# A change to a kernel

A Trainium2 kernel in raw Bass. Each change is traced through the code before it is run; then its result is given, and at the end why.

## The inputs

The reference program's inputs, by name, type and shape:

~~~text
L0_attn_a_hidden_states: float32 [2, 1024, 256]
L0_attn_a_Wq: float32 [256, 256]
L0_attn_a_bq: float32 [256]
L0_attn_a_Wk: float32 [256, 256]
L0_attn_a_bk: float32 [256]
L0_attn_a_Wv: float32 [256, 256]
L0_attn_a_bv: float32 [256]
L0_attn_a_Wo: float32 [256, 256]
L0_attn_a_bo: float32 [256]
L0_attn_b_wq: float32 [256, 256]
L0_attn_b_wk: float32 [256, 64]
L0_attn_b_wv: float32 [256, 64]
L0_attn_b_wo: float32 [256, 256]
L0_ffn_w_gate: float32 [256, 1024]
L0_ffn_w_up: float32 [256, 1024]
L0_ffn_w_down: float32 [1024, 256]
~~~

## The kernel

This version passes the check below. Parts that the changes do not touch are left out, as marked.

~~~python
from contextlib import ExitStack
import concourse.bass as bass
from concourse import mybir
F32 = mybir.dt.float32
BF16 = mybir.dt.bfloat16
ALU = mybir.AluOpType
ACT = mybir.ActivationFunctionType
AX = mybir.AxisListType
P = 128
BATCH, SEQ, D = 2, 1024, 256
TOKENS = BATCH * SEQ
TILES = TOKENS // P
BT = SEQ // P
DK = D // P
HEADS, HD = 32, 8
KV_HEADS = 8
WINDOW = 128
MASK = -10000000000.0
SCALE = 1.0 / float(HD) ** 0.5
EPS = 1e-5
INNER = 1024
BANK = 512
HALF = SEQ // BANK
GH = 4
GPB = HEADS // GH
GROUPS = BATCH * GPB
PARTS = 3
BLOCKS = 6
RUNS = ((0, 3), (3, 2), (5, 1))
ROWS = HD * BLOCKS
PAR = 64
UNITS = HALF * BT
CHUNKS = GH * BT
CPH = CHUNKS // HALF
LAG = 2
TILE_AT = 10
SHIFT = 3
TURN = 5
LEAD = CHUNKS - 2 * SHIFT
PRING = 4
CH = TOKENS // BANK
CT = BANK // P
BAND_AT = 7 * P
AREA = 23552
TWO_ONES = (1.0019378662109375, -1.0058441162109375)
VW = 32
def masked_blocks(unit):
    qh, kt = divmod(unit, BT)
    return [(kind, kt + kind - qh * (BANK // P)) for kind in (0, 1)
            if kt + kind < BT and (kt + kind) // (BANK // P) == qh]
def chunk_of(c):
    qh, r = divmod(c, CPH)
    head, qt = divmod(r, BT // HALF)
    return qh, head, qt
EVENTS = GH * UNITS + 2 * HALF
POOL_BANKS = (6, 0, 1, 7)
def freed_by(a, g):
    return EVENTS * (GROUPS * a + g)
def exp_event(a, g, u, head, ahead=True):
    start = isinstance(g, int) and g == 0 and u < LAG
    return freed_by(a, g) + GH * u + head + start + (u >= LAG) + (u >= BT + LAG) + (u >= TURN) + (
        u >= BT + TURN and ahead)
def turn_event(a, g, qh):
    if qh:
        return freed_by(a, g) + GH * TURN + 1
    if isinstance(g, int) and g == 0:
        return freed_by(a, 0)
    return freed_by(a, g) - EVENTS + GH * (BT + TURN) + 3
def ctx_event(a, g, qh):
    if qh == 0:
        return freed_by(a, g) + GH * (BT + LAG) + 2
    if isinstance(g, int) and g == GROUPS - 1:
        return freed_by(a, GROUPS) - 1
    return freed_by(a, g) + EVENTS + GH * LAG
# ... lines 75 to 78 left out
        last = g == GROUPS - 1
# ... lines 80 to 95 left out
    bank, needs = {}, {}
# ... lines 97 to 105 left out
BANK_OF, NEEDS = share_banks()
MASKED_UNITS = [u for u in range(UNITS) if masked_blocks(u)]
MPG = len(MASKED_UNITS)
def hybrid_kernel(nc, x_in, wq_a, bq_a, wk_a, bk_a, wv_a, bv_a, wo_a, bo_a,
                  wq_b, wk_b, wv_b, wo_b, w_gate, w_up, w_down, out):
    ctx = ExitStack()
    with ctx:
        def sb(name, shape, dt=F32):
            return ctx.enter_context(nc.sbuf_tensor(name, shape, dt))
        def sem(name):
            return ctx.enter_context(nc.semaphore(name))
        def dram(name, shape, dt):
            return nc.dram_tensor(name, shape, dt, kind="Internal").ap()
# ... lines 119 to 123 left out
        ctx_rows = [dram(f"ctx_rows{a}", (GROUPS, GH, VW, SEQ), F32) for a in range(2)]
        inv_rows = [dram(f"inv_rows{a}", (BATCH, HEADS, SEQ), F32) for a in range(2)]
        x = sb("x", [P, TILES, D])
        xn = sb("xn", [P, BT, D])
# ... lines 128 to 138 left out
        wkv_b = [sb(f"wkv_b{i}", [P, DK, KV_HEADS * HD]) for i in range(2)]
        wg = sb("wg", [P, DK, INNER])
        wu = sb("wu", [P, DK, INNER])
        wd = sb("wd", [P, INNER // P, D])
        bqk = sb("bqk", [P, 2, DK])
        bv_rows = sb("bv_rows", [P, D])
# ... lines 145 to 153 left out
        mT = sb("mT", [CPH * PARTS, HALF, P], BF16)
        sums = sb("sums", [P, BATCH, 2 * P])
        isums = sb("isums", [P, BATCH, 2 * P])
        area = sb("area", [P, AREA])
        def carve(at, shape, dt):
            n = 1
            for size in shape:
                n *= size
            end = at + n * (4 if dt == F32 else 2) // 4
            assert end <= AREA, end
            v = area[:, at:end]
            if dt != F32:
                v = v.bitcast(dt)
            names = "abcd"[:len(shape)]
            return v.rearrange("p (" + " ".join(names) + ") -> p " + " ".join(names),
                               **dict(zip(names, shape))), end
# ... lines 170 to 181 left out
        q_max_end = at
        hid, at = carve(0, [2, INNER // P, BANK], F32)
        gated, at = carve(at, [2, BANK], F32)
        mag, at = carve(at, [4, BANK], F32)
# ... lines 186 to 207 left out
        def xn_of(k, c):
            return xn_b if k == 2 and c >= 2 else xn
        psum = ctx.enter_context(nc.psum_tensor("psum", [P, 8, BANK], F32))
# ... lines 211 to 219 left out
        mrow_stored = sem("mrow_stored")
# ... lines 221 to 230 left out
        proj_ready, hi_done, rest_done, mid_done, lo_done = (
            sem(s) for s in ("proj_ready", "hi_done", "rest_done", "mid_done", "lo_done"))
        v_ready, v_done = sem("v_ready"), sem("v_done")
        vaug_ready = sem("vaug_ready")
        max_ready, max_used = sem("max_ready"), sem("max_used")
        split_done, mparts_ready = sem("split_done"), sem("mparts_ready")
        mT_ready, bank_freed = sem("mT_ready"), sem("bank_freed")
        st_ready, masked, pv_done = (sem(s) for s in ("st_ready", "masked", "pv_done"))
        isums_ready, ctxn_ready, o_ready = sem("isums_ready"), sem("ctxn_ready"), sem("o_ready")
        mask_started, max_started = sem("mask_started"), sem("max_started")
        x_biased, x_attended, x_fed = sem("x_biased"), sem("x_attended"), sem("x_fed")
        gate_ready, up_ready, silu_done, hid_done, mag_done, wins_done, tally_done, tally2_done, sparse_done, down_ready = (
            sem(s) for s in ("gate_ready", "up_ready", "silu_done", "hid_done", "mag_done", "wins_done",
                             "tally_done", "tally2_done", "sparse_done", "down_ready"))
        QUARTERS = [
            [(0, 0, P), (1, 0, P), (0, 1, P), (1, 1, P)],
            [(0, 0, P), (1, 0, KV_HEADS * HD), (0, 1, P)],
        ]
        PCH = [2 * len(q) for q in QUARTERS]
        PBASE = [0, BATCH * PCH[0]]
        VCH = [BT // 2, 1]
        VBASE = [0, BATCH * VCH[0]]
        def v_bank(a, b, v):
            if a:
                return 7 if b else 4
            return 4 + v if b == 0 and v < V_EARLY else 6 + v % 2
        ORDER = [[(0, 0), (1, 0), (0, 1), (1, 1), (2, 0), (3, 0), (2, 1), (3, 1)],
                 [(0, 0), (1, 0), (2, 0), (0, 1), (1, 1), (2, 1)]]
        def proj_bank(a, b, i):
            if a == 1 and b == 0:
                return 6 + i % 2
            if a == 1:
                return (0, 1, 2, 0, 1, 0)[i]
            return i % 2 if b else i % 4
        def turned_banks(k, c):
            if k == 2 and c == 3:
                return (0, 1)
            if k % 2 and c == 3:
                return (4, 5)
            return (2, 3) if (k == 2 and c == 2) or (k % 2 and c == 0) else (6, 7)
        O_BANKS = [(2, 3), (4, 5), (6, 7), (6, 7)]
        SD = 16 * len(RUNS)
        NQ = [len(q) for q in QUARTERS]
        QBASE = [0, BATCH * NQ[0]]
        w_a = [[wqkvo[0], wqkvo[1], wqkvo[2], wqkvo[3]], [wqo_b[0], wkv_b[0], wkv_b[1], wqo_b[1]]]
        STACK_DMAS = 64
        V_EARLY = 2
        V_CHUNKS = [(1, 5, CPH + 1, CPH + 3, CPH + 5, CPH + 7), (CPH + 3, CPH + 5, CPH + 7, CPH + 8)]
        V_TILES = BT // len(V_CHUNKS[1])
        P_CHUNKS = [range(0, CPH, 2), range(CPH + 2, CPH + 8, 2)]
        P_FIRST = [0, HALF + 1]
        def in_feed(a, g, c):
            return a == 1 and isinstance(g, int) and g == 0 and c < CPH
        def max_bank(a, g, c):
            return 6 if in_feed(a, g, c) else 2 + 2 * (c % 2)
        def turn_bank(a, g, qh):
            return 6 if in_feed(a, g, CPH * qh) else BANK_OF["turn", g, qh]
        SLOT = [0, 1, 2, 3, 0, 1, 2, 3] + [4, 5, 9, 6, 7, 8]
        def stored(slot, pairs):
            return SD * SLOT[:pairs].count(slot)
        def loads(G, buf):
            return STACK_DMAS // 2 * (G - buf) + STACK_DMAS
        block = ctx.enter_context(nc.Block())
        @block.sync
        def _(sp):
            def load_x(c):
                b, half = divmod(c, HALF)
                sp.dma_start(x[:, c * CT:(c + 1) * CT, :],
                             x_in[b, half * BANK:(half + 1) * BANK].rearrange("(t p) d -> p t d", p=P)
                             ).then_inc(x_loaded[c], 16)
# ... lines 301 to 313 left out
            def load_weights_b():
                for w, src in zip((*wqo_b, *wkv_b), (wq_b, wo_b, wk_b, wv_b)):
                    sp.dma_start(w[:], src.rearrange("(k p) n -> p k n", p=P)).then_inc(w_loaded[1], 16)
            def load_dense_weights():
                for w, src in ((wg, w_gate), (wu, w_up)):
                    sp.dma_start(w[:], src.rearrange("(k p) n -> p k n", p=P)).then_inc(wf_loaded, 16)
                sp.dma_start(wd[:].rearrange("p (h r) n -> p h r n", h=2),
                             w_down.rearrange("(h p r) n -> p h r n", h=2, r=4)).then_inc(wf_loaded, 16)
            def store_rows(a, b, j, lo, hi, done):
# ... lines 323 to 325 left out
                for q_part, (blk, many) in enumerate(RUNS):
# ... lines 327 to 333 left out
                    else:
                        stacks = ((q_stacks, k_stacks), (q_stacks_b, None))[a][w]
                        dst = stacks[g0 + lo // (GH * HD):g0 + hi // (GH * HD), :, :, to, :].rearrange(
                            "g h d k t -> (g h d) k t")
                    sp.dma_start(dst, src).then_inc(done, 16)
            def split_whole(a, b, j):
                sp.wait_ge(lo_done, PBASE[a] + b * PCH[a] + ORDER[a].index((j, 1)) + 1)
            def store_stacks(a, b, quarters):
                for j in quarters:
# ... lines 343 to 358 left out
            def store_first_stacks():
                for j in range(2):
                    split_whole(0, 0, j)
                    store_rows(0, 0, j, 0, GH * HD, lead_stored)
                sp.wait_ge(lead_stored, 2 * SD)
                load_max_stack(0, 0, 0)
                for j in range(2):
                    store_rows(0, 0, j, GH * HD, P, stacks_stored[SLOT[j]])
# ... lines 367 to 381 left out
            def load_st_rows(a, g, buf):
                for par in range(2):
                    lo = PAR * par
                    qs = (q_stacks, q_stacks_b)[a]
                    sp.dma_start(q_st[lo:lo + ROWS, buf, :, :],
                                 qs[g, par::2].rearrange("a d k t -> (d k) a t")).then_inc(st_loaded[buf], 16)
                    if a == 0:
                        sp.dma_start(k_st[lo:lo + ROWS, buf, :, :],
                                     k_stacks[g, par::2].rearrange("a d k t -> (d k) a t")).then_inc(st_loaded[buf], 16)
                    else:
                        sp.dma_start(k_st[lo:lo + ROWS, buf, 0, :],
                                     k_stacks_b[g].rearrange("d k t -> (d k) t")).then_inc(st_loaded[buf], 16)
            def load_max_stack(a, g, buf):
                if not isinstance(g, int) or g >= 2 or a:
                    sp.wait_ge(max_ready, CHUNKS * (GROUPS * a + g - 1))
                load_max_rows(a, g, buf)
            def load_st_stack(a, g, buf):
                if not isinstance(g, int) or g >= 2 or a:
                    sp.wait_ge(st_ready, GH * UNITS * (GROUPS * a + g - 1))
                load_st_rows(a, g, buf)
            def move_max(a, g, buf, qh):
                n = HALF * (GROUPS * a + g) + qh
                sp.wait_ge(bank_freed, turn_event(a, g, qh) + 1)
                if not isinstance(g, int) or n >= 4:
                    sp.wait_ge(mrow_loaded, 32 * (n - 3))
# ... lines 407 to 414 left out
            def store_ctx(a, g, qh):
                sp.wait_ge(bank_freed, ctx_event(a, g, qh) + 1)
                sp.dma_start(ctx_rows[a][g, :, :, qh * BANK:(qh + 1) * BANK], ctx_sb[:, qh, :]).then_inc(ctx_stored, 16)
            def group(a, g, buf, first=False, ahead=2):
                if ahead >= 1:
                    load_st_stack(a, g + 1, 1 - buf)
                else:
                    store_inverses(a, 0)
                if not first:
                    store_ctx(a, g - 1, 1)
                move_max(a, g, buf, 1)
                if ahead == 2:
                    load_max_stack(a, g + 2, buf)
                elif ahead == 1:
                    sp.wait_ge(max_ready, CHUNKS * (GROUPS * a + g + 1))
                    for c in range(HALF):
                        load_ctx(a, c)
                else:
                    sp.wait_ge(max_ready, CHUNKS * GROUPS * (a + 1))
                    sp.wait_ge(inv_stored, 16 * (BATCH * a + 1))
                    for c in range(HALF):
                        load_inv(a, c)
                store_ctx(a, g, 0)
                if ahead >= 1:
                    move_max(a, g + 1, 1 - buf, 0)
            def stored_all(a, batches):
                n = QBASE[a] + batches * NQ[a]
                for i in sorted(set(SLOT[QBASE[a]:n])):
                    sp.wait_ge(stacks_stored[i], stored(i, n))
            def load_sums(a, b):
                sp.dma_start(sums[:, b, :],
                             ctx_rows[a][b * GPB:(b + 1) * GPB, :, HD, :].rearrange(
                                 "g i (s c) -> g i s c", c=2 * P)).then_inc(sums_loaded, 16)
            def store_inverses(a, b):
                sp.wait_ge(isums_ready, BATCH * a + b + 1)
                sp.dma_start(inv_rows[a][b].rearrange("h (s c) -> h s c", c=2 * P),
                             isums[:, b, :]).then_inc(inv_stored, 16)
            def load_ctx(a, c):
                b, qh = divmod(c, HALF)
                for m in range(DK):
                    g0 = b * GPB + m * (GPB // DK)
                    sp.dma_start(ctxn[:, c % 2, m, :],
                                 ctx_rows[a][g0:g0 + GPB // DK, :, 0:HD, qh * BANK:(qh + 1) * BANK]
                                 ).then_inc(ctx_loaded[c % 2], 16)
            def load_inv(a, c):
                b, qh = divmod(c, HALF)
                hs = HEADS // DK
                for m in range(DK):
                    sp.dma_start(inv[:, c % 2, m, :],
                                 inv_rows[a][b, m * hs:(m + 1) * hs, qh * BANK:(qh + 1) * BANK].rearrange(
                                     "h (o t) -> h o t", o=1).to_broadcast((hs, HD, BANK))
                                 ).then_inc(ctx_loaded[c % 2], 16)
            for a in range(2):
# ... lines 468 to 485 left out
                if a == 0:
                    load_weights_b()
                stored_all(a, BATCH)
                with sp.Fori(0, GPB // 2) as i:
                    group(a, 2 * i + 1, 1)
# ... lines 491 to 506 left out
                store_inverses(a, 1)
                sp.wait_ge(inv_stored, 16 * BATCH * (a + 1))
                for c in (HALF, HALF + 1):
                    sp.wait_ge(o_ready, 8 * a + 2 * (c - 1))
# ... lines 511 to 519 left out
        def _(pe):
            def norm_transpose(k, c):
                n = 4 * k + c
                if k == 2 and c == 1:
                    pe.wait_ge(rest_done, PBASE[1] + 3)
                if k == 2 and c == 2:
                    pe.wait_ge(hid_done, 32)
                if k % 2 and c == 3:
                    pe.wait_ge(x_fed, 8 * (k // 2) + 2)
                if k == 2 and c == 3:
                    pe.wait_ge(rest_done, PBASE[1] + PCH[1] + 3)
                for tp in range(2):
                    pe.wait_ge(ln_xn, CT * n + 2 * tp + 2)
                    if 2 * n + tp >= 2:
                        pe.wait_ge(ln_evac, 2 * n + tp - 1)
                    for t in range(2):
                        for d in range(DK):
                            mm = pe.transpose(psum[:, turned_banks(k, c)[tp], (t * DK + d) * P:(t * DK + d + 1) * P],
                                              xn_of(k, c)[:, c % 2 * CT + 2 * tp + t, d * P:(d + 1) * P], ident[:])
                    mm.then_inc(ln_tr, 1)
            def project_half(a, b, i):
                j, half = ORDER[a][i]
                w, m, rows = QUARTERS[a][j]
                n = PBASE[a] + b * PCH[a] + i
                if i == 0:
                    pe.wait_ge(w_loaded[1] if a else wqk_loaded, 64 if a else 32)
                pe.wait_ge(ln_evac, 2 * (4 * 2 * a + HALF * b + half) + 2)
                if a == 1 and b == 1 and i < 3:
                    pe.wait_ge(hid_done, 32)
                else:
                    behind = 4 if a == 0 and b == 0 else 2
                    if n >= behind:
                        pe.wait_ge(rest_done, n - behind + 1)
                for k in range(DK):
                    mm = pe.matmul(psum[0:rows, proj_bank(a, b, i), :], w_a[a][w][:, k, m * P:m * P + rows],
                                   xnT[:, k, b * SEQ + half * BANK:b * SEQ + (half + 1) * BANK],
                                   start=(k == 0), stop=(k == DK - 1))
                mm.then_inc(proj_ready, 1)
            def project_v(a, b, v, tiles=None):
                if a == 1:
                    pe.wait_ge(x_fed, 4 + 4 * b)
                elif b == 0 and v == 0:
                    pe.wait_ge(w_loaded[0], 32)
                elif b == 0 and v == V_EARLY:
                    pe.wait_ge(ln_evac, 8)
                width = (D, KV_HEADS * HD)[a]
                per = BANK // width
                n = VBASE[a] + b * VCH[a] + v
                if n >= 2:
                    pe.wait_ge(v_done, n - 1)
                for t in tiles or range(per):
                    tok = b * SEQ + (v * per + t) * P
                    for k in range(DK):
                        mm = pe.matmul(psum[:, v_bank(a, b, v), t * width:(t + 1) * width], xnT[:, k, tok:tok + P],
                                       w_a[a][2][:, k, :], start=(k == 0), stop=(k == DK - 1))
                if not tiles or tiles[-1] == per - 1:
                    mm.then_inc(v_ready, 1)
            def max_scores(a, g, buf, c):
                qh, head, qt = chunk_of(c)
                tile, n = qh * (BT // HALF) + qt, CHUNKS * (GROUPS * a + g) + c
                if c == 0:
                    pe.wait_ge(max_loaded[buf], loads(GROUPS * a + g, buf))
                    if in_feed(a, g, c):
                        pe.wait_ge(rest_done, PBASE[1] + PCH[1])
                if not isinstance(g, int) or n >= 2:
                    pe.wait_ge(max_used, n if in_feed(a, g, c) else n - 1)
                for half in (1, 0):
                    lo = PAR * half
                    mm = pe.matmul(psum[:, max_bank(a, g, c) + half, :],
                                   q_max[lo:lo + ROWS, buf, head, tile * P:(tile + 1) * P],
                                   k_max_b[lo:lo + ROWS, buf, :] if a else k_max[lo:lo + ROWS, buf, head, :],
                                   start=True, stop=True)
                mm.then_inc(max_ready, 1)
            def take_bank(a, *user):
                if NEEDS[user] is not None:
                    pe.wait_ge(bank_freed, freed_by(a, 0) + NEEDS[user] + 1)
                elif a:
                    pe.wait_ge(bank_freed, freed_by(a, 0))
            def turn_max(a, g, qh):
                n = HALF * (GROUPS * a + g) + qh
                pe.wait_ge(mparts_ready, n + 1)
                take_bank(a, "turn", g, qh)
                bank = psum[:, turn_bank(a, g, qh), :].bitcast(BF16)
                pe.transpose(bank[0:CPH * PARTS, 0:P], mparts[:, qh].rearrange("p a c i -> p (a c i)"),
                             ident_bf[:]).then_inc(mT_ready, 1)
            def scores(a, g, buf, u, head, ahead):
                qh, kt = divmod(u, BT)
                if head == 0 and u == 0:
                    pe.wait_ge(st_loaded[buf], loads(GROUPS * a + g, buf))
                if head == 0 and kt == 0:
                    pe.wait_ge(mrow_loaded, 32 * (HALF * (GROUPS * a + g) + qh + 1))
                take_bank(a, "exp", g, u, head)
                lo = PAR * (head % 2)
                pe.matmul(psum[:, BANK_OF["exp", g, u, head], :],
                          k_st[lo:lo + ROWS + PARTS, buf, 0 if a else head // 2, kt * P:(kt + 1) * P],
                          q_st[lo:lo + ROWS + PARTS, buf, head // 2, qh * BANK:(qh + 1) * BANK],
                          start=True, stop=True).then_inc(st_ready, 1)
            def times_v(a, g, buf, u, part, ahead):
                qh, kt = divmod(u, BT)
                if part == 0:
                    if a == 1 and u in MASKED_UNITS:
                        pe.wait_ge(masked, MPG * g + MASKED_UNITS.index(u) + 1)
                    else:
                        pe.wait_ge(bank_freed, exp_event(a, g, u, GH - 1, ahead) + 1)
                    if u == 0:
                        pe.wait_ge(vaug_ready, GROUPS * a + g + 1)
                    if kt == 0:
                        take_bank(a, "ctx", g, qh)
                cols = slice(part * BANK // 2, (part + 1) * BANK // 2)
                for head in range(GH):
                    mm = pe.matmul(psum[head * VW:(head + 1) * VW, BANK_OF["ctx", g, qh], cols], vaug[:, buf, kt, head, :],
                                   probs[:, u % PRING, head, cols], start=(kt == 0 and part == 0),
                                   stop=(kt == BT - 1), skip_group_check=True)
                if part == 1:
                    mm.then_inc(pv_done, 1)
            def group(a, g, buf, first=False, ahead=True):
                for u in range(UNITS):
                    if u == TURN:
                        turn_max(a, g, 1)
                    if u == BT + TURN and ahead:
                        turn_max(a, g + 1, 0)
                    if not ahead and TILE_AT <= u < TILE_AT + CT:
                        project_tile(a, u - TILE_AT)
                    v = (u - LAG) % UNITS
                    of = (a, g, buf, v) if u >= LAG else (a, g - 1, 1 - buf, v)
                    for step in range(2):
                        scores(a, g, buf, u, 2 * step, ahead)
                        c = LEAD + 2 * u + step
                        if c < CHUNKS:
                            max_scores(a, g, buf, c)
                        elif ahead:
                            max_scores(a, g + 1, 1 - buf, c - CHUNKS)
                        if u < LAG and first:
                            scores(a, g, buf, u, 2 * step + 1, ahead)
                        else:
                            scores(a, g, buf, u, 2 * step + 1, ahead)
                            times_v(*of, step, ahead or u < LAG)
            def project_tile(a, tile):
                c, t = divmod(tile, 4)
                pair = t // 2
                if t == 0:
                    pe.wait_ge(ctxn_ready, 4 * a + c + 1)
                if c == 3 and t % 2 == 0:
                    pe.wait_ge(x_attended, 8 * a + 4 + pair + 1)
                for m in range(DK):
                    mm = pe.matmul(psum[:, O_BANKS[c][pair], t % 2 * D:(t % 2 + 1) * D],
                                   ctxn[:, c % 2, m, t * P:(t + 1) * P], w_a[a][3][:, m, :],
                                   start=(m == 0), stop=(m == DK - 1))
                if t % 2:
                    mm.then_inc(o_ready, 1)
            def project_out(a, c):
                for t in range(4):
                    project_tile(a, 4 * c + t)
            def gate_up(f, c, h, leading=(), rows=range(4)):
                pe.wait_ge(ln_evac, 2 * (4 * (2 * f + 1) + c) + 2)
                for r in rows:
                    n = 32 * f + 8 * c + 4 * h + r
                    cols = slice(h * 4 * P + r, (h + 1) * 4 * P, 4)
                    for w, base, done in ((wg, 0, gate_ready), (wu, 2, up_ready)):
                        if n >= 2:
                            pe.wait_ge(hid_done, n - 1)
                        for k in range(DK):
                            mm = pe.matmul(psum[:, base + r % 2, :], w[:, k, cols],
                                           xnT[:, k, c * BANK:(c + 1) * BANK], start=(k == 0), stop=(k == DK - 1))
                        mm.then_inc(done, 1)
                    if leading:
                        max_scores(1, 0, 0, leading[r])
            def down(f, c, first=0, last=INNER // P - 1, leading=()):
                half = INNER // P // 2
                pe.wait_ge(sparse_done, 8 * f + 2 * c + last // half + 1)
                if f == 0 and c == 2 and first == 0:
                    pe.wait_ge(v_done, VBASE[1] + VCH[1])
                if c == 1:
                    pe.wait_ge(ln_evac, 2 * (4 * (2 * f + 1) + 3) + 2)
                for pair in range(2):
                    if c and first == 0:
                        pe.wait_ge(x_fed, 8 * f + 2 * (c - 1) + pair + 1)
                    for t in range(2):
                        tok = (2 * pair + t) * P
                        to = psum[:, 4 + pair, t * D:(t + 1) * D]
                        for i in range(first, last + 1):
                            mm = pe.matmul(to, hid[:, c % 2, i, tok:tok + P], wd[:, i, :],
                                           start=(i == 0 and (c < 3 or t == 0)), stop=(i == INNER // P - 1),
                                           skip_group_check=(c == 3))
                        if t == 1 and last == INNER // P - 1:
                            mm.then_inc(down_ready, 1)
                        if leading:
                            max_scores(1, 0, 0, leading[2 * pair + t])
            def attend(a):
                if a == 0:
                    pe.wait_ge(rest_done, PCH[0])
                else:
                    pe.wait_ge(ln_evac, 2 * (4 * 2 + 2) + 2)
                    pe.wait_ge(rest_done, PBASE[1] + PCH[1] + 3)
                    pe.wait_ge(x_fed, 8)
                for c in range(CPH * a, LEAD):
                    if a == 1 and c == CPH + 1:
                        norm_transpose(2, 3)
                        turn_max(a, 0, 0)
                    if c in P_CHUNKS[a]:
                        project_half(a, 1, P_FIRST[a] + P_CHUNKS[a].index(c))
                    if c in V_CHUNKS[a]:
                        v = V_CHUNKS[a].index(c)
                        if a:
                            project_v(a, 1, 0, tiles=range(V_TILES * v, V_TILES * (v + 1)))
                        else:
                            project_v(a, *divmod(V_EARLY + v, VCH[0]))
                    if a == 0 and c == 1:
                        pe.wait_ge(v_done, V_EARLY)
                    if a == 0 and c == CPH + 3:
                        pe.wait_ge(rest_done, BATCH * PCH[a])
                        turn_max(a, 0, 0)
                    max_scores(a, 0, 0, c)
                pe.wait_ge(rest_done, PBASE[a] + BATCH * PCH[a])
                pe.wait_ge(v_done, VBASE[a] + BATCH * VCH[a])
                group(a, 0, 0, first=True)
                for i in range(0, (GROUPS - 2) // 2):
                    group(a, 2 * i + 1, 1)
                    group(a, 2 * i + 2, 0)
                group(a, GROUPS - 1, 1, ahead=False)
                for u in range(UNITS - LAG, UNITS):
                    for part in range(2):
                        times_v(a, GROUPS - 1, 1, u, part, False)
            pe.wait_ge(const_ready, 1)
            for c in range(HALF):
                norm_transpose(0, c)
                project_half(0, 0, 2 * c)
                project_half(0, 0, 2 * c + 1)
            norm_transpose(0, 2)
            for i in range(4, PCH[0]):
                project_half(0, 0, i)
            norm_transpose(0, 3)
            for v in range(V_EARLY):
                project_v(0, 0, v)
            for a in range(2):
                attend(a)
# ... lines 756 to 759 left out
                gate_up(a, 0, 0)
                pe.wait_ge(bank_freed, freed_by(a, GROUPS))
                norm_transpose(2 * a + 1, 1)
                gate_up(a, 0, 1)
                pe.wait_ge(ln_evac, 2 * (4 * (2 * a + 1) + 1) + 2)
                project_out(a, 2)
                gate_up(a, 1, 0)
                project_out(a, 3)
                down(a, 0)
                gate_up(a, 1, 1)
                norm_transpose(2 * a + 1, 2)
                norm_transpose(2 * a + 1, 3)
                gate_up(a, 2, 0)
                if a == 0:
                    norm_transpose(2, 0)
                    down(a, 1)
                    for i in range(3):
                        project_half(1, 0, i)
                    gate_up(a, 2, 1, rows=range(3))
                    norm_transpose(2, 1)
                    gate_up(a, 2, 1, rows=range(3, 4))
                    for i in range(3, PCH[1]):
                        project_half(1, 0, i)
                    project_v(1, 0, 0)
                    gate_up(a, 3, 0)
                    down(a, 2, leading=range(0, 4))
                    gate_up(a, 3, 1, leading=range(4, 8))
                    down(a, 3, last=INNER // P // 2 - 1, leading=range(8, 12))
                    norm_transpose(2, 2)
                    for i in range(3):
                        project_half(1, 1, i)
                    down(a, 3, first=INNER // P // 2, leading=range(12, 16))
                else:
                    down(a, 1)
                    gate_up(a, 2, 1)
                    gate_up(a, 3, 0)
                    gate_up(a, 3, 1)
                    down(a, 2)
                    down(a, 3, last=INNER // P // 2 - 1)
                    down(a, 3, first=INNER // P // 2)
        @block.scalar
        def _(act):
            def norm(k, c):
                n, lo = 4 * k + c, c % 2 * CT
                act.wait_ge(ln_mv, n + 1)
                if n == 0:
                    act.wait_ge(const_ready, 1)
                act.activation(std[:, lo:lo + CT], mv[:, lo:lo + CT, 1], ACT.Sqrt, bias=eps[:]).then_inc(ln_sd, 1)
            def copy_transposed(k, c):
                n = 4 * k + c
                for tp in range(2):
                    act.wait_ge(ln_tr, 2 * n + tp + 1)
                    act.copy(xnT[:, :, (c * CT + 2 * tp) * P:(c * CT + 2 * tp + 2) * P].rearrange(
                        "p d (t c) -> p d t c", t=2),
                        psum[:, turned_banks(k, c)[tp], :].rearrange("p (t d c) -> p d t c", t=2, d=DK)
                    ).then_inc(ln_evac, 1)
            def high(a, b, i):
                j, half = ORDER[a][i]
                w, m, rows = QUARTERS[a][j]
                n, s = PBASE[a] + b * PCH[a] + i, QBASE[a] + b * NQ[a] + j
                if SLOT[s] in SLOT[:s] and half == 0:
                    act.wait_ge(stacks_stored[SLOT[s]], stored(SLOT[s], s))
# ... lines 822 to 836 left out
            def middle(a, b, i):
                j, half = ORDER[a][i]
                w, m, rows = QUARTERS[a][j]
                n, s = PBASE[a] + b * PCH[a] + i, QBASE[a] + b * NQ[a] + j
                act.wait_ge(rest_done, n + 1)
                act.copy(parts[SLOT[s]][0:rows, 1, half * BANK:(half + 1) * BANK],
                         resid[a][n % 2][0:rows, :]).then_inc(mid_done, 1)
            def split_step(a, b, i):
                if i < PCH[a]:
                    high(a, b, i)
                if i:
                    middle(a, b, i - 1)
            def exps(a, g, u, ahead, like):
                G = GROUPS * a + g
                if not isinstance(g, int) or UNITS * G + u >= PRING:
                    act.wait_ge(pv_done, UNITS * G + u - PRING + 1)
                for head in range(GH):
                    act.wait_ge(st_ready, GH * (UNITS * G + u) + head + 1)
                    act.activation(probs[:, u % PRING, head, :],
                                   psum[:, BANK_OF["exp", like, u, head], :], ACT.Exp,
                                   scale=SCALE).then_inc(bank_freed, 1)
            def copy_turned(a, g, qh, like):
                n = HALF * (GROUPS * a + g) + qh
                act.wait_ge(mT_ready, n + 1)
                if not isinstance(g, int) or n >= 2:
                    act.wait_ge(mrow_stored, 16 * (n - 1))
                bank = psum[:, turn_bank(a, like, qh), :].bitcast(BF16)
                act.copy(mT[:, qh, :], bank[0:CPH * PARTS, 0:P]).then_inc(bank_freed, 1)
            def copy_ctx(a, g, qh, like):
                n = HALF * (GROUPS * a + g) + qh
                act.wait_ge(pv_done, UNITS * (GROUPS * a + g) + (qh + 1) * BT)
                if not isinstance(g, int) or n >= 2:
                    act.wait_ge(ctx_stored, 16 * (n - 1))
                act.copy(ctx_sb[:, qh, :], psum[:, BANK_OF["ctx", like, qh], :]).then_inc(bank_freed, 1)
            def group(a, g, like, first=False, ahead=True):
                for u in range(UNITS):
                    if u == LAG and not first:
                        copy_ctx(a, g - 1, 1, like - 1)
                    if u == BT + LAG:
                        copy_ctx(a, g, 0, like)
                    if u == TURN:
                        copy_turned(a, g, 1, like)
                    if u == BT + TURN and ahead:
                        copy_turned(a, g + 1, 0, like + 1)
                    if first and a == 0 and 1 <= u <= 2:
                        stacks_out(0, (u + 1,))
                    if first and a == 1 and u == BT:
                        stacks_out(1, range(3))
                    exps(a, g, u, ahead, like)
            def silu_and_size(f, c, h, turned=None):
                if c == 0 and h == 0:
                    act.wait_ge(ctx_stored, 16 * HALF * GROUPS * (f + 1))
# ... lines 889 to 903 left out
            def stacks_out(a, quarters):
                n = QBASE[a] + BATCH * NQ[a]
                for i in sorted(SLOT[n - NQ[a] + j] for j in quarters):
                    act.wait_ge(stacks_stored[i], stored(i, n))
            def attend(a):
                if a == 0:
                    copy_turned(a, 0, 0, 0)
                    stacks_out(0, range(2))
                group(a, 0, 0, first=True)
                with act.Fori(0, (GROUPS - 2) // 2) as i:
                    group(a, 2 * i + 1, 1)
                    group(a, 2 * i + 2, 2)
                group(a, GROUPS - 1, GROUPS - 1, ahead=False)
                norm(2 * a + 1, 0)
                copy_ctx(a, GROUPS - 1, 1, GROUPS - 1)
# ... lines 919 to 976 left out
        def _(dve):
# ... lines 978 to 994 left out
            def scale(k, c):
                n, lo = 4 * k + c, c % 2 * CT
                dve.wait_ge(ln_sd, n + 1)
                if k == 2 and c == 2:
                    dve.wait_ge(stacks_stored[9], SD)
                dve.reciprocal(rstd[:, lo:lo + CT], std[:, lo:lo + CT]).then_inc(ln_rstd, 1)
                dve.wait_ge(ln_rstd, n + 1)
                for t in range(CT):
                    if n >= 2 and t % 2 == 0:
                        dve.wait_ge(ln_tr, 2 * (n - 2) + t // 2 + 1)
                    dve.tensor_scalar(xn_of(k, c)[:, lo + t, :], x[:, c * CT + t, :], mv[:, lo + t, 0:1],
                                      rstd[:, lo + t:lo + t + 1], ALU.subtract, ALU.mult).then_inc(ln_xn, 1)
            def norm(k, c):
                measure(k, c)
                scale(k, c)
            def copy_v(a, b, v):
                dve.wait_ge(v_ready, VBASE[a] + b * VCH[a] + v + 1)
                bank = psum[:, v_bank(a, b, v), :]
                if a == 0:
                    dve.tensor_tensor(
                        vsb[:, b * GPB:(b + 1) * GPB, 2 * v:2 * v + 2, :].rearrange("p g k c -> p k g c"),
                        bank.rearrange("p (k g c) -> p k g c", k=2, g=GPB),
                        bv_rows[:].rearrange("p (o g c) -> p o g c", o=1, g=GPB).to_broadcast((P, 2, GPB, GH * HD)),
                        ALU.add).then_inc(v_done, 1)
                else:
                    dve.tensor_copy(
                        vsb[:, b * GPB:(b + 1) * GPB, :, 0:HD].rearrange("p g k c -> p k g c"),
                        bank.rearrange("p (k g c) -> p k g c", k=BT, g=GPB)).then_inc(v_done, 1)
            def rest(a, b, i):
                j, half = ORDER[a][i]
# ... lines 1025 to 1037 left out
            def low(a, b, i):
                j, half = ORDER[a][i]
                w, m, rows = QUARTERS[a][j]
                n, s = PBASE[a] + b * PCH[a] + i, QBASE[a] + b * NQ[a] + j
                dve.wait_ge(mid_done, n + 1)
                dve.tensor_tensor(parts[SLOT[s]][0:rows, 2, half * BANK:(half + 1) * BANK],
                                  resid[a][n % 2][0:rows, :],
                                  parts[SLOT[s]][0:rows, 1, half * BANK:(half + 1) * BANK],
                                  ALU.subtract).then_inc(lo_done, 1)
            def split_step(a, b, i):
                if i < PCH[a]:
                    rest(a, b, i)
                if i and b == 0:
                    low(a, b, i - 1)
            def maxima(a, g, c):
                qh, head, qt = chunk_of(c)
                r = c % CPH
                G = GROUPS * a + g
# ... lines 1056 to 1070 left out
            def group(a, g):
                for c in range(CHUNKS):
                    maxima(a, g + 1, c)
            def invert_sums(a, b):
                dve.wait_ge(sums_loaded, 16 * (BATCH * a + b + 1))
                dve.reciprocal(isums[:, b, :], sums[:, b, :]).then_inc(isums_ready, 1)
            def divide_ctx(a, c):
                dve.wait_ge(ctx_loaded[c % 2], 64 * (2 * a + c // 2 + 1))
                dve.tensor_tensor(ctxn[:, c % 2], ctxn[:, c % 2], inv[:, c % 2], ALU.mult).then_inc(ctxn_ready, 1)
            def add_attention(a, c):
                for pair in range(2):
                    n = 2 * c + pair
                    dve.wait_ge(o_ready, 8 * a + n + 1)
                    xs = x[:, 2 * n:2 * n + 2, :].rearrange("p t d -> p (t d)")
                    dve.tensor_tensor(xs, psum[:, O_BANKS[c][pair], :], xs, ALU.add).then_inc(x_attended, 1)
            def gated_product(f, c, h, r):
                n = 4 * (8 * f + 2 * c + h) + r
                if c >= 2 and h == 0 and r == 0:
                    dve.wait_ge(down_ready, 8 * f + 2 * (c - 1))
                dve.wait_ge(up_ready, n + 1)
                dve.wait_ge(silu_done, n + 1)
                dve.tensor_tensor(hid[:, c % 2, 4 * h + r, :], psum[:, 2 + r % 2, :], gated[:, r % 2, :],
                                  ALU.mult).then_inc(hid_done, 1)
            def hidden(f, c, h, follower=None, begun=0, leading=(), between=(), splits=(), scaled=()):
                n0 = 8 * f + 2 * c + h
                for r in range(begun, 4):
# ... lines 1097 to 1139 left out
                for i in splits[2:]:
                    split_step(1, 0, i)
            def add_down(f, c, leading=()):
                for pair in range(2):
                    if leading:
                        maxima(1, 0, leading[2 * pair])
                    dve.wait_ge(down_ready, 8 * f + 2 * c + pair + 1)
                    xs = x[:, 4 * c + 2 * pair:4 * c + 2 * pair + 2, :]
                    dve.tensor_tensor(xs, psum[:, 4 + pair, :].rearrange("p (t d) -> p t d", t=2), xs,
                                      ALU.add).then_inc(x_fed, 1)
                    if leading[2 * pair + 1:]:
                        maxima(1, 0, leading[2 * pair + 1])
            def attend(a):
                for c in range(CPH * a, CHUNKS):
                    if a == 0 or c > CPH:
                        maxima(a, 0, c)
                    if c in P_CHUNKS[a] or c - 2 in P_CHUNKS[a]:
                        split_step(a, 1, P_FIRST[a] + (c - P_CHUNKS[a][0]) // 2)
                    if a and c == V_CHUNKS[a][-1]:
                        copy_v(a, 1, 0)
                    if a == 0 and c in V_CHUNKS[a]:
                        copy_v(a, *divmod(V_EARLY + V_CHUNKS[a].index(c), VCH[0]))
                group(a, 0)
                with dve.Fori(0, GPB // 2) as i:
                    group(a, 2 * i + 1)
                    group(a, 2 * i + 2)
                with dve.Fori(GPB // 2, (GROUPS - 2) // 2) as i:
                    group(a, 2 * i + 1)
                    group(a, 2 * i + 2)
                invert_sums(a, 0)
                divide_ctx(a, 0)
                divide_ctx(a, 1)
# ... lines 1172 to 1236 left out
        def _(pool):
# ... lines 1238 to 1245 left out
            def extend_v(a, g, buf):
                G = GROUPS * a + g
                if not isinstance(g, int) or g >= 2:
                    pool.wait_ge(pv_done, UNITS * (G - 1))
                if isinstance(g, int) and g < 2:
                    pool.wait_ge(v_done, VBASE[a] + (g + 1) * VCH[a])
                pool.wait_ge(vaug_set, a + 1)
                src = vsb[:, g, :, 0:(GH * HD, HD)[a]]
# ... lines 1254 to 1258 left out
            def low(a, b, i):
                j, half = ORDER[a][i]
                w, m, rows = QUARTERS[a][j]
                n, s = PBASE[a] + b * PCH[a] + i, QBASE[a] + b * NQ[a] + j
                pool.wait_ge(mid_done, n + 1)
                pool.tensor_tensor(parts[SLOT[s]][0:rows, 2, half * BANK:(half + 1) * BANK],
                                  resid[a][n % 2][0:rows, :],
                                  parts[SLOT[s]][0:rows, 1, half * BANK:(half + 1) * BANK],
                                  ALU.subtract).then_inc(lo_done, 1)
            def split_max(a, g, qh):
                G = GROUPS * a + g
# ... lines 1270 to 1273 left out
                def view(t):
                    return t[:, qh, :].rearrange("p (a i) -> p a i", a=2)
# ... lines 1276 to 1287 left out
            def mask_probs(a, g, u, ahead):
                pool.wait_ge(bank_freed, exp_event(a, g, u, GH - 1, ahead) + 1)
                pool.sem_inc(mask_started, 1)
                for kind, tile in masked_blocks(u):
                    v = probs[:, u % PRING, :, tile * P:(tile + 1) * P]
                    if kind == 0:
                        ins = pool.affine_select(out=v, in_=v, compare_op=ALU.is_ge, fill=0.0, base=0,
                                                 pattern=[[0, GH], [-1, P]], channel_multiplier=1)
                    else:
                        ins = pool.affine_select(out=v, in_=v, compare_op=ALU.is_gt, fill=0.0, base=0,
                                                 pattern=[[0, GH], [1, P]], channel_multiplier=-1)
                ins.then_inc(masked, 1)
            def group(a, g, buf, ahead=True):
                for u in range(UNITS):
                    if u == SHIFT:
                        split_max(a, g, 1)
                    if u == BT + SHIFT and ahead:
                        split_max(a, g + 1, 0)
                    if a == 1 and u in MASKED_UNITS:
                        mask_probs(a, g, u, ahead)
                    if u == 6 and ahead:
                        extend_v(a, g + 1, 1 - buf)
            def make_band():
                pool.memset(band[:], MASK).then_inc(const_step, 1)
                pool.wait_ge(const_step, 2)
                pool.affine_select(out=band[:], in_=band[:], compare_op=ALU.is_ge, fill=0.0, base=WINDOW - BAND_AT,
                                   pattern=[[1, 15 * P]], channel_multiplier=-1).then_inc(const_step, 1)
                pool.wait_ge(const_step, 3)
                pool.affine_select(out=band[:], in_=band[:], compare_op=ALU.is_gt, fill=0.0, base=BAND_AT,
                                   pattern=[[-1, 15 * P]], channel_multiplier=1).then_inc(const_step, 1)
            for a in range(2):
# ... lines 1319 to 1332 left out
                if a == 0:
                    split_max(a, 0, 0)
                    pool.wait_ge(bias_loaded, 64)
                    pool.wait_ge(ln_xn, BATCH * BT)
                    pool.tensor_tensor(x[:], x[:], bo_rows[:].rearrange("p (o d) -> p o d", o=1).to_broadcast(
                        (P, TILES, D)), ALU.add).then_inc(x_biased, 1)
# ... lines 1339 to 1345 left out
_INS = ["L0_attn_a_hidden_states", "L0_attn_a_Wq", "L0_attn_a_bq", "L0_attn_a_Wk", "L0_attn_a_bk", "L0_attn_a_Wv",
        "L0_attn_a_bv", "L0_attn_a_Wo", "L0_attn_a_bo", "L0_attn_b_wq", "L0_attn_b_wk", "L0_attn_b_wv",
        "L0_attn_b_wo", "L0_ffn_w_gate", "L0_ffn_w_up", "L0_ffn_w_down"]
_OUTS = [((2, 1024, 256), "float32")]
def kernel(**inputs):
# ... lines 1351 to 1356 left out
    for name in _INS:
        a = _np.ascontiguousarray(inputs[name])
        arrays[f"in_{name}_dram"] = a
        args.append(nc.dram_tensor(f"in_{name}_dram", a.shape, _mybir.dt.from_np(a.dtype), kind="ExternalInput").ap())
    for i, (shape, dtype) in enumerate(_OUTS):
        dt = _mybir.dt.from_np(_np.dtype(dtype))
        args.append(nc.dram_tensor(f"out_{i}_dram", shape, dt, kind="ExternalOutput").ap())
# ... lines 1364 to 1367 left out
~~~

## The check

Each version is built for the chip and then run in the instruction-level simulator with its race detector on. The run must end, and the outputs must be finite and agree with the reference within bounds. A version can fail by a data race, a semaphore race, a deadlock, NaN or inf, wrong values, a read of memory that it has not written, or a refusal by the build. The simulator fills memory that was never written with NaN and refuses most reads of bytes that still belong to an earlier tile. The race detector takes semaphore waits and drains, with what follows from them, as order. Queue order serves between TensorE's matmuls and transposes, except in the row-tile case below; on another engine it does not order a compute instruction's write after an earlier compute instruction's read, whatever the distance. It also counts as data races, when nothing orders them, two engines on one PSUM bank and 32-partition quadrant, reads included; two matmuls from different row tiles of one tiling mode into one bank and quadrant; and two Pool instructions in which different Q7 cores both read or both write the same 16 partitions, the cores being counted from each operand's start partition. A wait on an engine's compute instruction covers its earlier compute instructions. Most reads of SBUF or PSUM bytes last written under another tensor's name are refused, padding included.

## Change 1, to the kernel above

~~~diff
--- before.py
+++ after.py
@@ -252,7 +252,7 @@
         VBASE = [0, BATCH * VCH[0]]
         def v_bank(a, b, v):
             if a:
-                return 7 if b else 4
+                return 6 if b else 4
             return 4 + v if b == 0 and v < V_EARLY else 6 + v % 2
         ORDER = [[(0, 0), (1, 0), (0, 1), (1, 1), (2, 0), (3, 0), (2, 1), (3, 1)],
                  [(0, 0), (1, 0), (2, 0), (0, 1), (1, 1), (2, 1)]]
@@ -623,6 +623,8 @@
                         pe.wait_ge(bank_freed, exp_event(a, g, u, GH - 1, ahead) + 1)
                     if u == 0:
                         pe.wait_ge(vaug_ready, GROUPS * a + g + 1)
+                    if u == 0 and a == 1 and g == 0:
+                        pe.wait_ge(v_done, VBASE[a] + BATCH * VCH[a])
                     if kt == 0:
                         take_bank(a, "ctx", g, qh)
                 cols = slice(part * BANK // 2, (part + 1) * BANK // 2)
@@ -703,7 +705,7 @@
                                            skip_group_check=(c == 3))
                         if t == 1 and last == INNER // P - 1:
                             mm.then_inc(down_ready, 1)
-                        if leading:
+                        if leading and leading[2 * pair + t] is not None:
                             max_scores(1, 0, 0, leading[2 * pair + t])
             def attend(a):
                 if a == 0:
@@ -731,7 +733,8 @@
                         turn_max(a, 0, 0)
                     max_scores(a, 0, 0, c)
                 pe.wait_ge(rest_done, PBASE[a] + BATCH * PCH[a])
-                pe.wait_ge(v_done, VBASE[a] + BATCH * VCH[a])
+                if a == 0:
+                    pe.wait_ge(v_done, VBASE[a] + BATCH * VCH[a])
                 group(a, 0, 0, first=True)
                 for i in range(0, (GROUPS - 2) // 2):
                     group(a, 2 * i + 1, 1)
@@ -778,15 +781,18 @@
                     gate_up(a, 2, 1, rows=range(3))
                     norm_transpose(2, 1)
                     gate_up(a, 2, 1, rows=range(3, 4))
-                    for i in range(3, PCH[1]):
+                    for i in range(3, PCH[1] - 1):
                         project_half(1, 0, i)
                     project_v(1, 0, 0)
+                    project_half(1, 0, PCH[1] - 1)
                     gate_up(a, 3, 0)
                     down(a, 2, leading=range(0, 4))
                     gate_up(a, 3, 1, leading=range(4, 8))
-                    down(a, 3, last=INNER // P // 2 - 1, leading=range(8, 12))
+                    down(a, 3, last=INNER // P // 2 - 1, leading=(8, None, 9, 10))
                     norm_transpose(2, 2)
-                    for i in range(3):
+                    project_half(1, 1, 0)
+                    max_scores(1, 0, 0, 11)
+                    for i in range(1, 3):
                         project_half(1, 1, i)
                     down(a, 3, first=INNER // P // 2, leading=range(12, 16))
                 else:
~~~

### Trace

1. The hunks in order:
- `v_bank`: project_v(1,1,0) moves from PSUM bank 7 to bank 6.
- `times_v`: a `v_done` wait is added for a=1, g=0, u=0, part 0.
- `down`: a None entry in `leading` skips a `max_scores`.
- `attend`: the `v_done` wait before `group` stays only for a=0.
- Feed: project_half(1,0,5) moves behind project_v(1,0,0); leading becomes (8, None, 9, 10); max_scores 11 moves behind project_half(1,1,0). The buffers are banks 0, 4, 6 and 7; the semaphores are proj_ready, v_ready and max_ready.

2. Constants. CPH=16, CHUNKS=32, LEAD=26, UNITS=16, GROUPS=16, PCH=[8,6], PBASE=[0,16], VCH=[4,1], VBASE=[0,8]. V_CHUNKS[1]=(19,21,23,24), V_TILES=2, and P_CHUNKS[1]=18,20,22 with P_FIRST[1]=3. PE `attend(1)` runs c=16..25.

3. Does the swap of project_half(1,0,5) and project_v(1,0,0) block anything? The half has n=21 and waits rest_done ≥ 20, which is the rest of i=3. The V product has n=8 and waits v_done ≥ 7 and x_fed ≥ 4. Neither waits on the other's result. x_fed 4 precedes the normalised rows that norm_transpose(2,1) already used. Banks 7 and 4 are distinct. DVE may consume the two in either order without holding PE. Closed.

4. Does the None entry lose a chunk? The calls are 8 at slot 0, nothing at slot 1, 9 and 10 at slots 2 and 3, then 11, then 12..15. `if leading and leading[2 * pair + t] is not None` lets 8 through, and the tuple is indexed 0..3. max_ready rises in the same order. Each in-feed call waits max_used ≥ n, so banks 6 and 7 are free of the previous chunk's reads. Closed for count and banks.

5. Can moving chunk 11 make a cycle? PE now runs norm_transpose(2,2), which waits hid_done 32 and the ln_xn values, then project_half(1,1,0), which waits ln_evac 22 and hid_done 32, and only then max_scores 11. A cycle would need DVE to sit in maxima 11 before hid_done 32 or before scale(2,2). That DVE sequence lies in `hidden` and other left-out lines, so it is undecided and not counted as a fault.

6. The late `v_done` wait. Without the wait before `group`, can scores overwrite bank 6 before DVE copies V? DVE does `copy_v(a, 1, 0)` at c=24, after maxima 24 and before maxima 25. In unit 0 PE runs scores head 0, max_scores 26, head 1, head 2, max_scores 27, head 3. The call for chunk c waits max_used for chunks up to c-2, so chunk 27 waits for maxima 25. That wait also covers the earlier copy_v on DVE. Head 3 of unit 0 and everything after it is therefore safe on bank 6.

7. Which head first takes bank 6? `share_banks` is partly left out. `POOL_BANKS` is (6, 0, 1, 7) and the feed's turn uses 6. The printed lines do not prove which head takes bank 6 first. The added wait in times_v comes at u=2, ahead of the first use of vaug. vaug_ready already depends on extend_v, which waits v_done for g < 2. No fault is shown here.

8. What else uses bank 6 around project_v(1,1,0)? `max_bank` gives banks 6 and 7 for c < 16, and from c=16 on it gives 2 to 5. `turn_bank(1, 0, 0)` evaluates in_feed(1, 0, 0), which is true, so it returns 6. At c=17 PE issues `turn_max(a, 0, 0)`, which writes partitions 0..47 of bank 6. ACT's `copy_turned` reads them and increments bank_freed. At c=19 PE now writes V tiles 0 and 1 over all 128 partitions of bank 6. Before the change they went to bank 7.

9. Which PE wait between c=17 and c=19 covers ACT's read?
- c=17: max_scores waits max_used for chunks up to 15.
- c=18: project_half(1,1,3) has n=25. It waits rest_done ≥ 24, which attend's entry wait of 25 already met. It also waits ln_evac ≥ 24 for half 1.
- c=18: max_scores waits max_used for chunks up to 16.
- c=19: project_v waits x_fed ≥ 8 and v_done ≥ 8, both old.
- None waits on bank_freed past `freed_by(1, 0)`.

10. Can one of these cover copy_turned indirectly? rest(1,1,3) on DVE may follow ACT's high part, but DVE runs maxima 18 before it, and PE first waits for maxima 19 at max_scores 21. That is behind the V write at c=19. maxima 16 precedes DVE's attend loop, and no printed line ties it to the turn copy.

11. One candidate is left: ln_evac 24, the second half of copy_transposed(2,3) on ACT. It covers copy_turned only if ACT issues copy_turned first. ACT's order there is left out. PE produces the transposes of (2,3) first and the turn second, both at c=17. An ACT stream in production order has copy_transposed ahead of copy_turned, and then ln_evac 24 says nothing about the turn copy.

12. Severity. The Trainium skill's PSUM page states that a TensorE write and a ScalarE read of one bank and quadrant at once raise a collision, whatever the bytes. Quadrants 0 and 1 are shared here. The PE writes themselves are in queue order, so the exposed pair is ACT's read against PE's V matmul.

13. Weighing. The swap in the feed closes, and the moved v_done wait is carried by max_used 26. The chunk 11 move rests on unseen DVE order. The new bank for V falls on the turn's bank two chunks after the turn, with no printed wait on the copy that empties it. The forecast is an unordered PSUM access between ACT's copy_turned and PE's project_v in bank 6, subject to ACT's unseen order.

Verdict before the run: it fails with a data race (chance of passing: 36 in 100).

### Result

The version failed with a data race.

~~~text
PsumBankConflict: PSUM bank conflict (core 0): PE WRITE(psum) and the earlier Activation READ(psum) both use PSUM bank 6, partitions 0-31, and nothing orders them: the earlier instruction is Activation instruction #1238 and engine PE is only synchronized with Activation instructions through #1237.
Prior Instruction I-15819 : ACT TensorCopy wait:S[mrow_stored]>=496 out=[dt.bfloat16@mT_set:[[256, 48], [1, 128]]] in=[dt.bfloat16@psum_set+6144:[[8192, 48], [1, 128]]]  update:S[bank_freed]++1
Current Instruction I-7897 :  PE Matmult wait:S[v_done]>=8 out=[dt.float32@psum_set+3072:[[4096, 128], [1, 64]]] in=[dt.float32@wkv_b1_set:[[128, 128], [1, 64]], dt.float32@xnT_set+1024:[[4096, 128], [1, 128]]] start_tensor_calc=True stop_tensor_calc=False tile_size=(128, 128) tile_position=(0, 0) 
~~~

## Trying a fix

Steps 8 to 11 found this: the PE write waiting `v_done` >= 8 is `project_v(1, 1, 0)`, Activation #1238 (`mrow_stored` >= 496) is `copy_turned(1, 0, 0)`, and PE's order ends at #1237. The bank 6 choice needs a wait on `bank_freed` 1088 + 1.

~~~diff
--- before.py
+++ after.py
@@ -559,4 +559,6 @@
                 if a == 1:
                     pe.wait_ge(x_fed, 4 + 4 * b)
+                    if b:
+                        pe.wait_ge(bank_freed, turn_event(a, 0, 0) + 1)
                 elif b == 0 and v == 0:
                     pe.wait_ge(w_loaded[0], 32)
~~~

The wait for 1089 counts exactly the turn copy's increment, as `move_max` does. PE has issued that turn at c=17, and #1238 directly follows the Activation instruction PE already knows, so a cycle is unlikely. The remaining risk is a hidden fault: `share_banks` may give bank 6 to a head before head 3 of unit 0, ahead of the order that `max_scores` 27 supplies after `copy_v`. The printed pool order makes that less likely. Chance of passing: 84 in 100.

The patched version passed the check.

The run confirms that a wait on the turn copy's own increment ends the conflict, and that no cycle or later fault follows in the simulator; the patched version was not run on a chip. The patch cures the fault. It gives up the overlap of the first V tiles with that copy; at the later V chunks the wait already holds. The branch in `attend` that calls `project_v(a, 1, 0, ...)` would serve as well. How `share_banks` deals out bank 6 stays in left-out lines.

## Why change 1 failed

The deciding rule, from the check and the Trainium skill's PSUM page, is that two engines on one bank and quadrant need an order, reads included. The earlier kernel kept this V product in bank 7, away from the turn. On a chip the collision is possible whenever the two overlap: an error status and wrong reads, by that page; not run.

The trace in hindsight. The forecast was right. Steps 8 to 11 decided it, by the right cause, and their counts stand.

Step 13 claims more than it shows in "the moved v_done wait is carried by max_used 26": by step 6 that covers only head 3 of unit 0 and later; heads 0 to 2 rest on `BANK_OF`, left out.

Step 11 guessed ACT's unseen order, and the message bears it out. Step 5's cycle and step 7's bank order lie in left-out lines; the patched version keeps both arrangements and passes.

To carry over. When a matmul output moves to another PSUM bank, list every other engine's last access, read or write, to that bank in the quadrants written, and find a wait that covers it: on its own increment, on a later compute instruction of its engine, or through another engine that has waited for it. A wait on an earlier instruction of the same engine does not cover it.
